# A change to a kernel

A Trainium2 kernel in Tile for eight cores. Each change is traced through the code before it is run; then its result is given, and at the end why.

## The inputs

From the reference program:

~~~python
kernel_name = 'mk_sandwich_d1_jaxref_r8_e312d3'
~~~

The reference program's inputs, by name, type and shape, before any split over the cores:

~~~text
L0_attn_x: bfloat16 [16, 256, 128]
L0_attn_W_qkv: bfloat16 [128, 384]
L0_attn_b_qkv: bfloat16 [384]
L0_attn_W_out: bfloat16 [128, 128]
L0_attn_b_out: bfloat16 [128]
L0_ffn_Wfc_s: bfloat16 [128, 512]
L0_ffn_bfc_s: bfloat16 [512]
L0_ffn_Wproj_s: bfloat16 [512, 128]
L0_ffn_bproj_s: bfloat16 [128]
L0_ffn_Wr: bfloat16 [128, 8]
L0_ffn_Wfc: bfloat16 [8, 128, 512]
L0_ffn_bfc: bfloat16 [8, 512]
L0_ffn_Wproj: bfloat16 [8, 512, 128]
L0_ffn_bproj: bfloat16 [8, 128]
~~~

## The kernel

This version passes the check below.

~~~python
import math
import concourse.bass as bass
import concourse.tile as tile
from concourse import mybir
from concourse.kernels.custom_comms.operand import get_peer_info
from concourse.libnrt import PhysicalAddress, logical_to_physical_core_id
F32 = mybir.dt.float32
F16 = mybir.dt.float16
BF16 = mybir.dt.bfloat16
U32 = mybir.dt.uint32
ALU = mybir.AluOpType
ACT = mybir.ActivationFunctionType
P = 128
D = 128
NB = 2
NT = 4
H = 16
NE = 8
C = 4
HID = C * P
SCALE = 8 ** -0.5
CH = 64
def input_shard_spec():
    return {"L0_attn_x": (("core_a", "core_b", "hbm"), None, None)}
def kernel(tc, ins, outs):
    nc = tc.nc
    out = outs[0]
    x = ins["L0_attn_x"]
    with (
        tc.sbuf_pool(name="const", bufs=1) as cp,
        tc.sbuf_pool(name="wts", bufs=1) as wp,
        tc.sbuf_pool(name="act", bufs=1) as ap,
        tc.sbuf_pool(name="work", bufs=3) as wk,
        tc.psum_pool(name="ph", bufs=2) as ph,
        tc.psum_pool(name="pa", bufs=2) as pa,
        tc.psum_pool(name="py", bufs=2) as py,
    ):
        nc.scalar.preload_act_table_set("natural_log_exp_and_others")
        x_sb = ap.tile([P, NB, 2, D], BF16, name="x_sb")
        xr = x[:, :, :].rearrange("b (p j) d -> b p j d", j=2)
        wqkv = wp.tile([P, 3 * D], BF16, name="wqkv")
        brow = wp.tile([P, 3 * D], BF16, name="brow")
        borow = wp.tile([P, D], BF16, name="borow")
        nc.sync.dma_start(out=x_sb[:, 0, :, :], in_=xr[0])
        nc.scalar.dma_start(out=wqkv[:], in_=ins["L0_attn_W_qkv"][:, :])
        nc.sync.dma_start(out=x_sb[:, 1, :, :], in_=xr[1])
        def zero(t, eng=None):
            (eng or nc.vector).memset(t.bitcast(F32), 0.0)
        onesr = cp.tile([P, P], F16, name="onesr")
        zero(onesr[:])
        nc.vector.memset(onesr[0:1, :], 1.0)
        ident = cp.tile([P, P], F16, name="ident")
        zero(ident[:])
        zero(brow[:])
        hblk = cp.tile([P, H], F32, name="hblk")
        nc.vector.memset(hblk[:], 1.0)
        mask01 = cp.tile([P, CH], F16, name="mask01")
        nc.vector.memset(mask01[:], 1.0)
        negm = cp.tile([P, 8, CH], BF16, name="negm")
        zero(negm[:])
        zero(borow[:])
        zrow = cp.tile([1, HID], BF16, name="zrow")
        zero(zrow[:])
        nc.scalar.dma_start(out=brow[0:1, :], in_=ins["L0_attn_b_qkv"][None, :])
        wout = wp.tile([P, D], BF16, name="wout")
        nc.sync.dma_start(out=wout[:], in_=ins["L0_attn_W_out"][:, :])
        nc.sync.dma_start(out=borow[0:1, :], in_=ins["L0_attn_b_out"][None, :])
        wrr = wp.tile([P, 2, NE], BF16, name="wrr")
        nc.sync.dma_start(out=wrr[:, 0, :], in_=ins["L0_ffn_Wr"][:, :])
        nc.sync.dma_start(out=wrr[:, 1, :], in_=ins["L0_ffn_Wr"][P - 1:P, :].broadcast_to([P, NE]))
        wraw = wp.tile([P, 9, HID], BF16, name="wraw")
        wlast = wp.tile([P, 9, HID], BF16, name="wlast")
        wfc = [wp.tile([P, HID], F16, name=f"wfc{e}") for e in range(9)]
        wpj = wp.tile([P, 9, C, D], BF16, name="wpj")
        bpj = wp.tile([P, D], BF16, name="bpj")
        zero(bpj[:])
        L = P - 1
        nc.sync.dma_start(out=wlast[L:P, :, :], in_=zrow[:].unsqueeze(1).broadcast_to([1, 9, HID]))
        nc.sync.dma_start(out=wraw[L:P, 1:9, :], in_=ins["L0_ffn_bfc"][None, :, :])
        nc.sync.dma_start(out=wraw[L:P, 0, :], in_=ins["L0_ffn_bfc_s"][None, :])
        for lo, hi in ((0, 2), (2, 5), (5, 8)):
            n = hi - lo
            nc.sync.dma_start(out=wraw[0:L, lo + 1:hi + 1, :], in_=ins["L0_ffn_Wfc"][lo:hi, 0:L, :].rearrange("e k h -> k e h"))
            nc.sync.dma_start(out=wlast[0:L, lo + 1:hi + 1, :],
                              in_=ins["L0_ffn_Wfc"][lo:hi, L:P, :].rearrange("e k h -> k e h").broadcast_to([L, n, HID]))
            nc.sync.dma_start(out=wpj[:, lo + 1:hi + 1, :, :],
                              in_=ins["L0_ffn_Wproj"][lo:hi, :, :].rearrange("e (p c) d -> p e c d", c=C))
        nc.sync.dma_start(out=wraw[0:L, 0, :], in_=ins["L0_ffn_Wfc_s"][0:L, :])
        nc.sync.dma_start(out=wlast[0:L, 0, :], in_=ins["L0_ffn_Wfc_s"][L:P, :].broadcast_to([L, HID]))
        nc.sync.dma_start(out=wpj[:, 0, :, :], in_=ins["L0_ffn_Wproj_s"][:, :].rearrange("(p c) d -> p c d", c=C))
        nc.sync.dma_start(out=bpj[1:9, :], in_=ins["L0_ffn_bproj"][:, :])
        nc.sync.dma_start(out=bpj[0:1, :], in_=ins["L0_ffn_bproj_s"][None, :])
        nc.gpsimd.affine_select(out=ident[:], in_=ident[:], compare_op=ALU.not_equal, fill=1.0, base=0,
                                pattern=[[-1, P]], channel_multiplier=1)
        epsc = cp.tile([P, 1], F32, name="epsc")
        nc.vector.memset(epsc[:], 1e-5)
        lnc = cp.tile([P, 1], F32, name="lnc")
        nc.vector.memset(lnc[:], math.log(2.0 / D))
        for c in range(2):
            sl = slice(c * CH, (c + 1) * CH)
            nc.gpsimd.affine_select(out=negm[sl, :, :], in_=negm[sl, :, :], compare_op=ALU.is_ge, fill=-1.0e30, base=0,
                                    pattern=[[0, 8], [1, CH]], channel_multiplier=-1)
        nc.gpsimd.affine_select(out=hblk[:], in_=hblk[:], compare_op=ALU.is_ge, fill=0.0, base=0,
                                pattern=[[-8, H]], channel_multiplier=1)
        nc.gpsimd.affine_select(out=hblk[:], in_=hblk[:], compare_op=ALU.is_ge, fill=0.0, base=7,
                                pattern=[[8, H]], channel_multiplier=-1)
        for c in range(2):
            sl = slice(c * CH, (c + 1) * CH)
            nc.gpsimd.affine_select(out=mask01[sl, :], in_=mask01[sl, :], compare_op=ALU.is_ge, fill=0.0, base=0,
                                    pattern=[[1, CH]], channel_multiplier=-1)
        hsel = cp.tile([P, 4], F32, name="hsel")
        identb = cp.tile([P, P], BF16, name="identb")
        vflat = [ap.tile([P, 2 * H * 2 * 9], F16, name=f"vblk{b}") for b in range(NB)]
        vblk = [v[:].rearrange("p (i h c e) -> p i h c e", i=2, h=H, c=2) for v in vflat]
        for b in range(NB):
            zero(vflat[b][:])
            for c in range(2):
                nc.gpsimd.memset(vblk[b][c * CH:(c + 1) * CH, :, :, c, 8:9], 1.0)
        iota8 = cp.tile([P, NE], F32, name="iota8")
        nc.gpsimd.iota(iota8[:], pattern=[[1, NE]], base=0, channel_multiplier=0,
                       allow_small_or_imprecise_dtypes=True)
        neghalf = cp.tile([P, NT], F32, name="neghalf")
        nc.gpsimd.memset(neghalf[:], -0.5)
        gate = [ap.tile([P, 2, 9], F32, name=f"gate{b}") for b in range(NB)]
        gh = [ap.tile([P, 2, P], F16, name=f"gh{b}") for b in range(NB)]
        for b in range(NB):
            nc.gpsimd.memset(gate[b][:], 1.0)
            zero(gh[b][:], nc.gpsimd)
        def rsqrt_pool(dst, var):
            ve = wk.tile([P, 2], F32, name="ve")
            n = var.shape[1]
            nc.vector.tensor_scalar(out=ve[:, 0:n], in0=var, scalar1=1e-5, scalar2=None, op0=ALU.add)
            nc.gpsimd.tensor_tensor(out=dst, in0=ve[:, 0:n], in1=neghalf[:, 0:n], op=ALU.pow)
        def rsqrt_act(dst, var):
            n = var.shape[1]
            lnv = wk.tile([P, 2], F32, name="lnv")
            nc.scalar.activation(lnv[:, 0:n], var, ACT.Ln, bias=epsc[:])
            nc.scalar.activation(dst, lnv[:, 0:n], ACT.Exp, scale=-0.5)
        wqs = cp.tile([P, D], F16, name="wqs")
        bqs = cp.tile([P, D], F16, name="bqs")
        def scale_wq():
            nc.vector.tensor_scalar(out=wqs[:], in0=wqkv[:, 0:D], scalar1=SCALE, scalar2=None, op0=ALU.mult)
        def scale_bq():
            nc.vector.tensor_scalar(out=bqs[:], in0=brow[:, 0:D], scalar1=SCALE, scalar2=None, op0=ALU.mult)
        x1 = [[ap.tile([P, D], F32, name=f"x1_{b}{i}") for i in range(2)] for b in range(NB)]
        xf = [[ap.tile([P, D], F16, name=f"xf{b}{i}") for i in range(2)] for b in range(NB)]
        for b in range(NB):
            for i in range(2):
                nc.vector.memset(xf[b][i][:, D - 1:D], 1.0)
        xfT = [ap.tile([P, 2 * P], F16, name=f"xfT{b}") for b in range(NB)]
        acc = [[ap.tile([P, D], F32, name=f"acc{b}{i}") for i in range(2)] for b in range(NB)]
        out0 = ap.tile([P, 2, D], BF16, name="out0")
        out1 = ap.tile([P, 2, D], BF16, name="out1")
        wr = wp.tile([P, NE], F16, name="wr")
        S = [dict() for _ in range(NB)]
        def gather(cc, sem, dst, src):
            for arm in tc.SwitchCoreId([mybir.EngineType.Pool]):
                rank = arm.logical % 8
                first = arm.logical - rank
                at = [PhysicalAddress.from_phys(logical_to_physical_core_id(first + r, arm.node_id_4), node_id=arm.node_id_4)
                      for r in range(8)]
                if rank == 0:
                    cc.wait_entry_barrier(synchronizes=[dst[:]])
                    arrivals = sum(bin(get_peer_info(at[r], at[0]).peer_dma_mask).count("1") for r in range(1, 8))
                    cc.wait_inc(sem, arrivals, acquire=[dst[:]])
                else:
                    to = get_peer_info(at[rank], at[0])
                    cc.remote_dma(dst[:, rank, :], src, remote_sem=sem, pid=to.peer_pid, routing_id=to.peer_routing_id,
                                  dma_engine_mask=to.peer_dma_mask)
        hgs = {}
        ones2 = onesr[:].unsqueeze(1).broadcast_to([P, 2, P])
        def warm(n, pool, tag):
            w = pool.tile([P, 4, P], F32, name=tag)
            for _ in range(n):
                nc.tensor.matmul(w[:], lhsT=onesr[:], rhs=onesr[:].unsqueeze(1).broadcast_to([P, 4, P]), start=True, stop=True)
        def warm_s(b, n):
            for _ in range(n):
                nc.tensor.matmul(S[b]["ko"][:, 288:512], lhsT=onesr[:], rhs=ones2[:, :, 0:112], start=False, stop=True, skip_group_check=True)
        def warm_o(b, n):
            for _ in range(n):
                nc.tensor.matmul(S[b]["ko"][:, 0:256], lhsT=onesr[:], rhs=ones2, start=True, stop=True, skip_group_check=True)
        def ln1_bn(b, i):
            if i == 0:
                S[b]["mv"] = wk.tile([P, 2, 2], F32, name="mv")
                S[b]["rs"] = wk.tile([P, 2], F32, name="rs")
                S[b]["st1"] = [wk.tile([P, 6], F32, name="st", bufs=8) for _ in range(2)]
            nc.vector.bn_stats(out=S[b]["st1"][i][:], in_=x_sb[:, b, i, :])
        def ln1_fin(b):
            for i in range(2):
                nc.vector.bn_aggr(out=S[b]["mv"][:, i, :], in_=S[b]["st1"][i][:])
            rsqrt_act(S[b]["rs"][:], S[b]["mv"][:, :, 1])
        def ln1_apply(b):
            mv, rs = S[b]["mv"], S[b]["rs"]
            xn = wk.tile([P, 2, D], F16, name="xn", bufs=2)
            if b == 0:
                S[1]["tp2"] = S[0]["tp2"] = pa.tile([P, NB, 2, P], F16, name="a")
            tp = S[b]["tp2"][:, b, :, :]
            for i in range(2):
                nc.vector.tensor_scalar(out=xn[:, i, :], in0=x_sb[:, b, i, :], scalar1=mv[:, i, 0:1], scalar2=rs[:, i:i + 1],
                                        op0=ALU.subtract, op1=ALU.mult)
                nc.tensor.transpose(tp[:, i, :], xn[:, i, :], ident[:])
            S[b]["tp"] = tp
        def xnt(b, copy):
            xnT = wk.tile([P, 256], F16, name="xnT", bufs=2)
            copy(xnT[:].rearrange("k (p j) -> k j p", j=2), S[b]["tp"])
            S[b]["xnT"] = xnT
        def q_bias(b, q_ps, k_ps, one_bank):
            nc.tensor.matmul(k_ps, lhsT=brow[:, D:2 * D], rhs=ones2, start=True, stop=False, skip_group_check=True)
            nc.tensor.matmul(q_ps, lhsT=bqs[:], rhs=ones2, start=not one_bank, stop=False, skip_group_check=True)
            S[b]["qk"] = [q_ps, k_ps]
        def v_bias(b, v_ps):
            nc.tensor.matmul(v_ps[:], lhsT=onesr[:], rhs=brow[:, 2 * D:3 * D].unsqueeze(1).broadcast_to([P, 2, D]),
                             start=True, stop=False, skip_group_check=True)
            S[b]["v"] = v_ps
        def qk(b):
            xnT, qk_ps = S[b]["xnT"], S[b]["qk"]
            nc.tensor.matmul(qk_ps[0], lhsT=wqs[:], rhs=xnT[:], start=False, stop=True, skip_group_check=True)
            nc.tensor.matmul(qk_ps[1], lhsT=wqkv[:, D:2 * D], rhs=xnT[:], start=False, stop=True, skip_group_check=True)
        def expj(b, j):
            ee = wk.tile([P, 256], F16, name="eej", bufs=2)
            nc.scalar.activation(ee[:], S[b]["qk"][j], ACT.Exp)
            S[b].setdefault("ee", {})[j] = ee[:]
        def expf(b, both):
            ee = wk.tile([P, 2, 256], F16, name="ee", bufs=1)
            nc.scalar.activation(ee[:], both, ACT.Exp)
            S[b]["ee"] = [ee[:, j, :] for j in range(2)]
            S[b]["eef"] = ee[:]
        def vmm(b):
            xnT, v_ps = S[b]["xnT"], S[b]["v"]
            for i in range(2):
                nc.tensor.matmul(v_ps[:, i, :], lhsT=xnT[:, i * P:(i + 1) * P], rhs=wqkv[:, 2 * D:3 * D],
                                 start=False, stop=True, skip_group_check=True)
        def vev(b, c, copy):
            sl = slice(c * CH, (c + 1) * CH)
            copy(vblk[b][sl, :, :, c, 0:8], S[b]["v"][sl, :, :].rearrange("p i (h e) -> p i h e", h=H))
        def ee_min(ee):
            nc.vector.tensor_scalar(out=ee, in0=ee, scalar1=1.0, scalar2=1e-4, op0=ALU.min, op1=ALU.add)
        def feat(b, j):
            nm = "qk"[j] + "T"
            dst = ap.tile([P, 256], F16, name=f"{nm}{b}")
            S[b][nm] = dst
            nc.vector.scalar_tensor_tensor(out=dst[:], in0=S[b]["qk"][j], scalar=1.0001, in1=S[b]["ee"][j],
                                           op0=ALU.add, op1=ALU.max)
        def qx_new(b):
            S[b]["qx"] = ap.tile([P, 4, 256], F16, name=f"qx{b}")
        def qxa(b, j):
            nc.scalar.activation(S[b]["qx"][:, j, :], S[b]["qT"][:], ACT.Copy, scale=hsel[:, j:j + 1])
        def qxv(b, j):
            nc.vector.tensor_scalar(out=S[b]["qx"][:, j, :], in0=S[b]["qT"][:], scalar1=hsel[:, j:j + 1], scalar2=None, op0=ALU.mult)
        def kt(b):
            ko = py.tile([P, 512], F32, name="y")
            S[b]["ko"] = ko
            S[b]["o"] = ko[:, 0:288].rearrange("p (h c e) -> p h c e", h=H, c=2)
            ktp = ko[:, 384:512].bitcast(F16).rearrange("p (i n) -> p i n", i=2)
            for i in range(2):
                nc.tensor.transpose(ktp[:, i, :], S[b]["kT"][:, i * P:(i + 1) * P], ident[:])
            S[b]["ktp"] = ktp
        def ktev(b):
            ktok = ap.tile([P, 2, P], F16, name=f"ktok{b}")
            nc.vector.tensor_copy(ktok[:], S[b]["ktp"])
            S[b]["ktok"] = ktok
        def sc_mask(b):
            S[b]["PT"] = wk.tile([P, 2, H, CH], F16, name="PT", bufs=2)
            s1 = ph.tile([P, 2, 2, 4, CH], F32, name="h")
            s0 = ph.tile([P, 2, 2, 4, CH], F32, name="h")
            S[b]["s"] = [s0[:, 0, :, :, :], s0[:, 1, :, :, :], s1[:, 0, :, :, :], s1[:, 1, :, :, :]]
            S[b]["s1"] = s1
            for r in (2, 3, 1):
                nc.tensor.matmul(S[b]["s"][r], lhsT=identb[:], rhs=negm[:], start=True, stop=False, skip_group_check=True)
        def sc(b):
            kT, qx, sps = S[b]["kT"], S[b]["qx"], S[b]["s"]
            for i in range(2):
                for c in range(2):
                    for r in range(4):
                        t0 = i * P + c * CH
                        nc.tensor.matmul(sps[r][c * CH:(c + 1) * CH, i, :, :],
                                         lhsT=kT[32 * r:32 * r + 32, t0:t0 + CH],
                                         rhs=qx[32 * r:32 * r + 32, :, t0:t0 + CH],
                                         start=(r == 0 and i == 0), stop=(i == 1), skip_group_check=True)
        def relu2(b):
            nc.scalar.activation(S[b]["PT"][:, :, 8:16, :].rearrange("p i (r j) q -> p i r (j q)", r=2),
                                 S[b]["s1"][:].rearrange("p r i j q -> p i r (j q)"), ACT.Relu)
        def relu(b, r):
            nc.scalar.activation(S[b]["PT"][:, :, 4 * r:4 * r + 4, :], S[b]["s"][r], ACT.Relu)
        def relu_r(b, r):
            nc.scalar.activation(S[b]["PT"][:, :, 4 * r:4 * r + 4, :], S[b]["s"][r], ACT.Relu)
        def relu_i(b, r, i, eng):
            dst, src = S[b]["PT"][:, i, 4 * r:4 * r + 4, :], S[b]["s"][r][:, i, :, :]
            if eng is nc.scalar:
                nc.scalar.activation(dst, src, ACT.Relu)
            else:
                nc.vector.tensor_scalar(out=dst, in0=src, scalar1=0.0, scalar2=None, op0=ALU.max)
        def relu_v(b, r):
            nc.vector.tensor_scalar(out=S[b]["PT"][:, :, 4 * r:4 * r + 4, :], in0=S[b]["s"][r], scalar1=0.0, scalar2=None,
                                    op0=ALU.max)
        def maskv(b):
            nc.vector.tensor_tensor(out=S[b]["PT"][:, :, 0:4, :], in0=S[b]["s"][0],
                                    in1=mask01[:].unsqueeze(1).unsqueeze(1).broadcast_to([P, 2, 4, CH]), op=ALU.mult)
        def states(b):
            ktok = S[b]["ktok"]
            st_ps = py.tile([P, 3, H, 9], F32, name="y")
            plan = [[(0, 0)], [(0, 0), (0, 1)], [(0, 0), (0, 1), (1, 0)]]
            for g, parts in enumerate(plan):
                for n, (i, c) in enumerate(parts):
                    nc.tensor.matmul(st_ps[:, g, :, :], lhsT=ktok[:, i, :], rhs=vblk[b][:, i, :, c, :],
                                     start=(n == 0), stop=(n == len(parts) - 1), skip_group_check=True)
            S[b]["st"] = st_ps
        def stm(b):
            t = wk.tile([P, 3, H, 9], F16, name="stm")
            nc.vector.tensor_tensor(out=t[:], in0=S[b]["st"][:],
                                    in1=hblk[:].unsqueeze(1).unsqueeze(3).broadcast_to([P, 3, H, 9]), op=ALU.mult)
            S[b]["stm"] = t
        def ao(b, spans, first=False):
            PT, o_ps = S[b]["PT"], S[b]["o"]
            for lo, hi in spans:
                for i in range(2):
                    for h in range(lo, hi):
                        nc.tensor.matmul(o_ps[i * CH:(i + 1) * CH, h, :, :], lhsT=PT[:, i, h, :], rhs=vblk[b][:, i, h, :, :],
                                         start=(first and h == lo), stop=False, skip_group_check=True)
                first = False
        def ao_states(b):
            qT, st, o_ps = S[b]["qT"], S[b]["stm"], S[b]["o"]
            for i in range(2):
                for c in range(2):
                    g = 2 * i + c
                    if g == 0:
                        continue
                    nc.tensor.matmul(o_ps[i * CH:(i + 1) * CH, :, c, :], lhsT=qT[:, g * CH:(g + 1) * CH], rhs=st[:, g - 1, :, :],
                                     start=False, stop=(c == 1), skip_group_check=True)
        def nrm_add(b):
            S[b]["rec"] = wk.tile([P, H, 2], F32, name="rec")
            nc.vector.tensor_scalar(out=S[b]["rec"][:], in0=S[b]["o"][:, :, :, 8], scalar1=1e-6, scalar2=None, op0=ALU.add)
        def nrm_rec(b):
            nc.vector.reciprocal(out=S[b]["rec"][:], in_=S[b]["rec"][:])
        def nrm1(b):
            nrm_add(b)
            nrm_rec(b)
        def nrm2(b):
            o_sb = wk.tile([P, 2, H, 8], F16, name="o_sb")
            nc.vector.tensor_tensor(out=o_sb[:].rearrange("p c h e -> p h c e"), in0=S[b]["o"][:, :, :, 0:8],
                                    in1=S[b]["rec"][:].unsqueeze(3).broadcast_to([P, H, 2, 8]), op=ALU.mult)
            S[b]["osb"] = o_sb
        def tpo(b):
            o_sb = S[b]["osb"]
            tp = S[b]["ktp"]
            for c in range(2):
                nc.tensor.transpose(tp[:, c, :], o_sb[:, c, :, :].rearrange("p h e -> p (h e)"), ident[:])
            S[b]["tpo"] = tp
        def yp_bias(b):
            y_ps = pa.tile([P, 2, D], F32, name="a")
            nc.tensor.matmul(y_ps[:], lhsT=onesr[:], rhs=borow[:].unsqueeze(1).broadcast_to([P, 2, D]), start=True, stop=False,
                             skip_group_check=True)
            S[b]["yp"] = y_ps
        def ot(b, copy):
            oT = wk.tile([P, 2, 2, CH], F16, name="oT")
            copy(oT[:].rearrange("p i c q -> p c i q"), S[b]["tpo"].rearrange("p c (i q) -> p c i q", i=2))
            S[b]["oT"] = oT
        def wo(b):
            oT, y_ps = S[b]["oT"], S[b]["yp"]
            oTj = oT[:].rearrange("p i c q -> p (i c q)").rearrange("p (n j) -> p j n", j=2)
            for i in range(2):
                nc.tensor.matmul(y_ps[:, i, :], lhsT=oTj[:, i, :], rhs=wout[:], start=False, stop=True, skip_group_check=True)
        def pair(b, m, r):
            mv = wk.tile([P, 2, 2], F32, name="mvp", bufs=4)
            rs = wk.tile([P, 2], F32, name="rsp", bufs=4)
            S[b][m] = [mv[:, i, :] for i in range(2)]
            S[b][m + "t"] = mv
            S[b][r] = [rs[:, i:i + 1] for i in range(2)]
            S[b][r + "t"] = rs
            return mv, rs
        lnp = {}
        def ln_bn(b, m, i, src):
            if i == 0:
                lnp[b, m] = [wk.tile([P, 6], F32, name="st", bufs=8) for _ in range(2)]
            nc.vector.bn_stats(out=lnp[b, m][i][:], in_=src)
        def ln_fin(b, m, r, rsqrt):
            mv, rs = pair(b, m, r)
            for i in range(2):
                nc.vector.bn_aggr(out=mv[:, i, :], in_=lnp[b, m][i][:])
            rsqrt(rs[:], mv[:, :, 1])
        def ln_joint(b, src, m, r, rsqrt=rsqrt_pool):
            for i in range(2):
                ln_bn(b, m, i, src(i))
            ln_fin(b, m, r, rsqrt)
        def vx_eps(b):
            S[b]["vxe"] = ap.tile([P, 2], F32, name=f"vxe{b}")
            nc.vector.tensor_scalar(out=S[b]["vxe"][:], in0=S[b]["mv"][:, :, 1], scalar1=1e-5, scalar2=None, op0=ALU.add)
        def cov(b, i):
            if i == 0:
                S[b]["cov"] = wk.tile([P, 2], F32, name="cov")
            junk = wk.tile([P, D], F32, name="prod", bufs=2)
            nc.vector.scalar_tensor_tensor(out=junk[:], in0=x_sb[:, b, i, :], scalar=S[b]["mv"][:, i, 0:1],
                                           in1=S[b]["yp"][:, i, :], op0=ALU.subtract, op1=ALU.mult,
                                           accum_out=S[b]["cov"][:, i:i + 1])
        def rsqrt_act2(dst, var):
            lnv = wk.tile([P, 2], F32, name="lnv")
            nc.scalar.activation(lnv[:], var, ACT.Ln, bias=epsc[:])
            nc.scalar.activation(dst, lnv[:], ACT.Exp, scale=-0.5)
            S[0]["rs2"] = wk.tile([P, 2], F32, name="rs2", bufs=1)
            nc.scalar.activation(S[0]["rs2"][:], lnv[:], ACT.Exp, scale=-0.5, bias=lnc[:])
        def vy_half(b):
            S[b]["vy"] = wk.tile([P, 2], F32, name="vy")
            nc.vector.tensor_scalar(out=S[b]["vy"][:], in0=S[b]["mvbt"][:, :, 1], scalar1=D / 2.0, scalar2=None, op0=ALU.mult)
        def x1_w2(b):
            S[b]["w"] = [wk.tile([P, 1], F32, name="w", bufs=4) for _ in range(2)]
            for i in range(2):
                nc.vector.scalar_tensor_tensor(out=S[b]["w"][i][:], in0=S[b]["vy"][:, i:i + 1], scalar=S[b]["rb"][i],
                                               in1=S[b]["cov"][:, i:i + 1], op0=ALU.mult, op1=ALU.add)
        def x1_rs_act(b):
            S[b]["rc"], lnv = [], [wk.tile([P, 1], F32, name="lnv1") for _ in range(2)]
            for i in range(2):
                nc.scalar.activation(lnv[i][:], S[b]["w"][i][:], ACT.Ln, bias=S[b]["vxe"][:, i:i + 1],
                                     scale=S[b]["rs2"][:, i:i + 1])
            for i in range(2):
                rc = wk.tile([P, 1], F32, name="rc1", bufs=4)
                nc.scalar.activation(rc[:], lnv[i][:], ACT.Exp, scale=-0.5)
                S[b]["rc"].append(rc[:])
        def x1_rs_pool(b):
            S[b]["rs2"] = wk.tile([P, 2], F32, name="rs2b", bufs=1)
            nc.vector.tensor_scalar(out=S[b]["rs2"][:], in0=S[b]["rbt"][:], scalar1=2.0 / D, scalar2=None, op0=ALU.mult)
            ve = wk.tile([P, 2], F32, name="ve1")
            for i in range(2):
                nc.vector.scalar_tensor_tensor(out=ve[:, i:i + 1], in0=S[b]["w"][i][:], scalar=S[b]["rs2"][:, i:i + 1],
                                               in1=S[b]["vxe"][:, i:i + 1], op0=ALU.mult, op1=ALU.add)
            rc = wk.tile([P, 2], F32, name="rc2", bufs=1)
            nc.gpsimd.tensor_tensor(out=rc[:], in0=ve[:], in1=neghalf[:, 0:2], op=ALU.pow)
            S[b]["rc"] = [rc[:, i:i + 1] for i in range(2)]
        def x1_mean(b):
            S[b]["mc"] = [wk.tile([P, 1], F32, name="mc", bufs=4) for _ in range(2)]
            for i in range(2):
                nc.vector.scalar_tensor_tensor(out=S[b]["mc"][i][:], in0=S[b]["mvb"][i][:, 0:1], scalar=S[b]["rb"][i],
                                               in1=S[b]["mv"][:, i, 0:1], op0=ALU.mult, op1=ALU.add)
        def x1_add(b, i):
            nc.vector.scalar_tensor_tensor(out=x1[b][i][:], in0=S[b]["yp"][:, i, :], scalar=S[b]["rb"][i],
                                           in1=x_sb[:, b, i, :], op0=ALU.mult, op1=ALU.add)
        def xf_apply(b, i):
            nc.vector.tensor_scalar(out=xf[b][i][:, 0:D - 1], in0=x1[b][i][:, 0:D - 1], scalar1=S[b]["mc"][i][:],
                                    scalar2=S[b]["rc"][i], op0=ALU.subtract, op1=ALU.mult)
        def xf_tr(b, i):
            if i == 0:
                S[b]["tpx"] = pa.tile([P, 2 * P], F16, name="a")
            nc.tensor.transpose(S[b]["tpx"][:, i * P:(i + 1) * P], xf[b][i][:], ident[:])
        def xf_ev(b, copy):
            copy(xfT[b][:], S[b]["tpx"][:])
        def x1_fix(b):
            for i in range(2):
                cm = wk.tile([P, 1], F32, name="cm")
                nc.gpsimd.tensor_tensor(out=cm[:], in0=S[b]["mvb"][i][:, 0:1], in1=S[b]["rb"][i], op=ALU.mult)
                nc.gpsimd.tensor_scalar(out=x1[b][i][:], in0=x1[b][i][:], scalar1=cm[:], scalar2=0.0,
                                        op0=ALU.subtract, op1=ALU.add)
        def logits(b):
            lg = pa.tile([P, 2, NE], F32, name="a")
            for i in range(2):
                nc.tensor.matmul(lg[:, i, :], lhsT=xfT[b][:, i * P:(i + 1) * P], rhs=wr[:], start=True, stop=True)
            S[b]["lg"] = lg
        def route_max(b):
            S[b]["mx"] = wk.tile([P, 2, NE], F32, name="mx")
            for i in range(2):
                nc.vector.max(out=S[b]["mx"][:, i, :], in_=S[b]["lg"][:, i, :])
        def route_ix(b):
            S[b]["ix"] = wk.tile([P, 2, NE], U32, name="ix")
            for i in range(2):
                nc.vector.max_index(out=S[b]["ix"][:, i, :], in_max=S[b]["mx"][:, i, :], in_values=S[b]["lg"][:, i, :])
        def route_dd(b):
            S[b]["dd"] = wk.tile([P, 2], F32, name="dd")
            mx = S[b]["mx"]
            nc.vector.tensor_tensor(out=S[b]["dd"][:], in0=mx[:, :, 0], in1=mx[:, :, 1], op=ALU.subtract)
        def route_ixf(b):
            S[b]["ixf"] = wk.tile([P, 2, 2], F32, name="ixf")
            nc.vector.tensor_copy(S[b]["ixf"][:], S[b]["ix"][:, :, 0:2])
        def route1(b):
            route_max(b)
            route_ix(b)
            route_dd(b)
            route_ixf(b)
        def tanh(b):
            th = wk.tile([P, 2], F32, name="th")
            nc.scalar.activation(th[:], S[b]["dd"][:], ACT.Tanh, scale=0.5)
            S[b]["th"] = th
        def route2(b):
            ixf = S[b]["ixf"]
            oh = wk.tile([P, 2, 2, NE], F32, name="oh")
            nc.vector.tensor_tensor(out=oh[:], in0=iota8[:].unsqueeze(1).unsqueeze(1).broadcast_to([P, 2, 2, NE]),
                                    in1=ixf[:].rearrange("p i k -> p k i").unsqueeze(3).broadcast_to([P, 2, 2, NE]),
                                    op=ALU.is_equal)
            nc.vector.tensor_scalar(out=oh[:], in0=oh[:], scalar1=0.5, scalar2=None, op0=ALU.mult)
            sm = wk.tile([P, 2, NE], F32, name="sm")
            df = wk.tile([P, 2, NE], F32, name="df")
            nc.vector.tensor_tensor(out=df[:], in0=oh[:, 0, :, :], in1=oh[:, 1, :, :], op=ALU.subtract)
            nc.vector.tensor_tensor(out=sm[:], in0=oh[:, 0, :, :], in1=oh[:, 1, :, :], op=ALU.add)
            S[b].update(df=df, sm=sm)
        def route3(b):
            df, sm, th = S[b]["df"], S[b]["sm"], S[b]["th"]
            for i in range(2):
                nc.vector.scalar_tensor_tensor(out=gate[b][:, i, 1:9], in0=df[:, i, :], scalar=th[:, i:i + 1], in1=sm[:, i, :],
                                               op0=ALU.mult, op1=ALU.add)
        gTs = {}
        def gate_h(b):
            nc.gpsimd.tensor_copy(gh[b][:, :, 0:9], gate[b][:])
        def gate_tr(b):
            S[b]["gtp"] = pa.tile([P, 2, P], F16, name="a")
            for i in range(2):
                nc.tensor.transpose(S[b]["gtp"][:, i, :], gh[b][:, i, :], ident[:])
        def gate_ev(b, copy):
            gTs[b] = wk.tile([P, 2, P], F16, name="gT", bufs=2)
            copy(gTs[b][:], S[b]["gtp"][:])
        def cols(u):
            return slice(0, 256) if u[2] is None else slice(u[2] * P, (u[2] + 1) * P)
        def fc(u):
            e, b, t = u
            h_ps = ph.tile([P, C, 256], F32, name="h")
            for c in range(C):
                wsl = wfc[e][:].rearrange("p (q c) -> p c q", c=C)[:, c, :]
                nc.tensor.matmul(h_ps[:, c, cols(u)], lhsT=wsl, rhs=xfT[b][:, cols(u)], start=True, stop=True)
            hgs[u] = h_ps
        def act(u):
            hg = wk.tile([P, C, 256], F16, name="hg", bufs=5)
            nc.scalar.activation(hg[:, :, cols(u)], hgs[u][:, :, cols(u)], ACT.Gelu_apprx_tanh)
            hgs[u] = hg
        yps = {}
        def tiles_of(u):
            return list(range(2)) if u[2] is None else [u[2]]
        def proj(u, spare=False):
            e, b, t = u
            hg = hgs.pop(u)
            tiles = tiles_of(u)
            y_ps = pa.tile([P, 2, D], F32, name="a") if spare else py.tile([P, 2, D], F32, name="y")
            for i in tiles:
                if e == 0:
                    nc.tensor.matmul(y_ps[:, i, :], lhsT=gTs[b][:, i, :], rhs=bpj[:], start=(i == tiles[0]), stop=False,
                                     skip_group_check=True)
                for c in range(C):
                    nc.tensor.matmul(y_ps[:, i, :], lhsT=hg[:, c, i * P:(i + 1) * P], rhs=wpj[:, e, c, :],
                                     start=(e != 0 and c == 0 and i == tiles[0]), stop=(c == C - 1), skip_group_check=True)
            yps[u] = y_ps
        def accum(u, i):
            e, b, t = u
            y_ps = yps[u]
            if e == 1:
                nc.vector.tensor_scalar(out=acc[b][i][:], in0=y_ps[:, i, :], scalar1=gate[b][:, i, e:e + 1], scalar2=None,
                                        op0=ALU.mult)
            else:
                nc.vector.scalar_tensor_tensor(out=acc[b][i][:], in0=y_ps[:, i, :], scalar=gate[b][:, i, e:e + 1],
                                               in1=acc[b][i][:], op0=ALU.mult, op1=ALU.add)
        def f_center(b, i):
            nc.vector.tensor_scalar(out=acc[b][i][:], in0=acc[b][i][:], scalar1=S[b]["mvd"][i][:, 0:1], scalar2=None,
                                    op0=ALU.subtract)
        def f_out(b, i, dst):
            nc.vector.scalar_tensor_tensor(out=dst, in0=acc[b][i][:], scalar=S[b]["rd"][i], in1=x1[b][i][:], op0=ALU.mult,
                                           op1=ALU.add)
        fst = {}
        def f_bn(b, i):
            fst[i] = wk.tile([P, 6], F32, name="st", bufs=8)
            nc.vector.bn_stats(out=fst[i][:], in_=acc[b][i][:])
        def f_fin(b, i):
            mv = wk.tile([P, 2], F32, name="mvc", bufs=4)
            rd = wk.tile([P, 1], F32, name="rc", bufs=4)
            S[b].setdefault("mvd", {})[i] = mv[:]
            S[b].setdefault("rd", {})[i] = rd[:]
            nc.vector.bn_aggr(out=mv[:], in_=fst[i][:])
            rsqrt_act(rd[:], mv[:, 1:2])
        def back_tables():
            nc.scalar.preload_act_table_set("natural_log_exp_and_others")
        def switch_tables(rc):
            junk = wk.tile([P, 1], F32, name="junk")
            nc.scalar.activation(junk[:], rc, ACT.Gelu_apprx_tanh)
        every0 = ap.tile([P, 8, 2 * D], BF16, name="every0")
        every1 = ap.tile([P, 8, 2 * D], BF16, name="every1")
        outr = out[:, :, :].rearrange("(r b) (p j) d -> b p r (j d)", b=NB, j=2)
        nc.gpsimd.memset(every1[:].rearrange("p r f -> p (r f)").bitcast(F32), 0.0)
        units = [(e, b, None) for b in range(NB) for e in (1, 2, 3, 4, 5, 6, 7, 8, 0)][:-2]
        units += [(e, 1, i) for i in range(2) for e in (8, 0)]
        for e in list(range(1, 9)) + [0]:
            nc.gpsimd.tensor_tensor(out=wfc[e][:], in0=wraw[:, e, :], in1=wlast[:, e, :], op=ALU.subtract)
        ET = mybir.EngineType
        with tc.manual_schedule(engines={ET.PE, ET.DVE, ET.Activation}):
            V, A = nc.vector.tensor_copy, nc.scalar.copy
            warm(6, ph, "h")
            ln1_bn(0, 0)
            ln1_bn(0, 1)
            ln1_fin(0)
            scale_wq()
            ln1_bn(1, 0)
            scale_bq()
            nc.vector.tensor_copy(identb[:], ident[:])
            q0 = ph.tile([P, 256], F32, name="h")
            k0 = ph.tile([P, 256], F32, name="h")
            q_bias(0, q0[:], k0[:], False)
            ln1_apply(0)
            v0 = py.tile([P, 2, D], F32, name="y")
            v1 = pa.tile([P, 2, D], F32, name="a")
            v_bias(0, v0[:])
            v_bias(1, v1[:])
            ln1_bn(1, 1)
            ln1_fin(1)
            xnt(0, V)
            nc.vector.tensor_reduce(out=hsel[:], in_=hblk[:].rearrange("p (r j) -> p j r", r=4),
                                    axis=mybir.AxisListType.X, op=ALU.add)
            qk(0)
            expj(0, 0)
            expj(0, 1)
            ln1_apply(1)
            vmm(0)
            xnt(1, A)
            ee_min(S[0]["ee"][0])
            feat(0, 0)
            qx_new(0)
            ee_min(S[0]["ee"][1])
            qxa(0, 0)
            qxa(0, 1)
            qxv(0, 2)
            feat(0, 1)
            qxv(0, 3)
            qk1 = pa.tile([P, 2, 256], F32, name="a")
            q_bias(1, qk1[:, 0, :], qk1[:, 1, :], True)
            qk(1)
            expf(1, qk1[:])
            vev(0, 0, V)
            vev(0, 1, A)
            sc_mask(0)
            kt(0)
            sc(0)
            vmm(1)
            ktev(0)
            ee_min(S[1]["eef"])
            relu2(0)
            maskv(0)
            relu_i(0, 1, 0, nc.vector)
            relu_i(0, 1, 1, nc.scalar)
            states(0)
            stm(0)
            feat(1, 0)
            warm_o(0, 2)
            ao(0, ((8, 16), (0, 4), (4, 8)), True)
            ao_states(0)
            vev(1, 0, A)
            vev(1, 1, A)
            nrm1(0)
            nrm2(0)
            feat(1, 1)
            qx_new(1)
            for j in range(4):
                qxa(1, j)
            sc_mask(1)
            yp_bias(0)
            tpo(0)
            ot(0, V)
            kt(1)
            sc(1)
            wo(0)
            ktev(1)
            vx_eps(0)
            relu2(1)
            for i in range(2):
                ln_bn(0, "mvb", i, S[0]["yp"][:, i, :])
            ln_fin(0, "mvb", "rb", rsqrt_act2)
            cov(0, 0)
            cov(0, 1)
            vy_half(0)
            x1_w2(0)
            x1_rs_act(0)
            x1_add(0, 0)
            x1_add(0, 1)
            x1_mean(0)
            relu_r(1, 1)
            switch_tables(S[0]["rc"][1])
            states(1)
            warm_o(1, 7)
            xf_apply(0, 0)
            xf_tr(0, 0)
            xf_apply(0, 1)
            warm_o(1, 1)
            xf_tr(0, 1)
            xf_ev(0, V)
            warm_o(1, 2)
            x1_fix(0)
            nc.vector.tensor_tensor(out=wr[:], in0=wrr[:, 0, :], in1=wrr[:, 1, :], op=ALU.subtract)
            maskv(1)
            stm(1)
            vx_eps(1)
            fc(units[0])
            act(units[0])
            logits(0)
            ao(1, ((8, 16), (4, 8), (0, 4)), True)
            ao_states(1)
            fc(units[1])
            route_max(0)
            route_ix(0)
            route_dd(0)
            nrm_add(1)
            route_ixf(0)
            nrm_rec(1)
            tanh(0)
            act(units[1])
            nrm2(1)
            route2(0)
            route3(0)
            U = units
            mid = {
                0: lambda: (yp_bias(1), tpo(1), ot(1, V)),
                3: lambda: gate_tr(0),
                4: lambda: gate_ev(0, A),
                5: lambda: (xf_tr(1, 0), xf_tr(1, 1), xf_ev(1, A)),
                6: lambda: logits(1),
                9: lambda: tanh(1),
                12: lambda: gate_tr(1),
                13: lambda: gate_ev(1, A),
            }
            def accs(n, between=()):
                accum(U[n], 0)
                for f in between:
                    f()
                accum(U[n], 1)
            yp1 = lambda i: S[1]["yp"][:, i, :]
            dve = {
                0: lambda: (gate_h(0), accum(U[0], 0), wo(1), ln_bn(1, "mvb", 0, yp1(0)), ln_bn(1, "mvb", 1, yp1(1)),
                            ln_fin(1, "mvb", "rb", rsqrt_pool), cov(1, 0), cov(1, 1), vy_half(1),
                            accum(U[0], 1), x1_w2(1), x1_rs_pool(1)),
                1: lambda: (accs(1), x1_add(1, 0), x1_add(1, 1), x1_mean(1)),
                2: lambda: accs(2, [lambda: (xf_apply(1, 0), xf_apply(1, 1), x1_fix(1))]),
                7: lambda: (accs(7), route1(1)),
                8: lambda: (accs(8), route2(1)),
                9: lambda: (route3(1), accs(9), gate_h(1)),
                10: lambda: (accs(10, [lambda: (ln_bn(0, "mvd", 0, acc[0][0][:]), ln_bn(0, "mvd", 1, acc[0][1][:]))]),
                             ln_fin(0, "mvd", "rd", rsqrt_pool)),
                11: lambda: accs(11, [lambda: (f_center(0, 0), f_center(0, 1))]),
                12: lambda: accs(12, [lambda: (f_out(0, 0, out0[:, 0, :]), f_out(0, 1, out0[:, 1, :]))]),
            }
            ahead = {n: [n + 2] for n in range(18)}
            ahead[15], ahead[16], ahead[17] = [17, 18], [19], []
            def slot(n):
                for k, m in enumerate(ahead.get(n, [])):
                    fc(U[m])
                    if k == 0 and n in mid:
                        mid[n]()
                    act(U[m])
                if n == 16:
                    back_tables()
                proj(U[n], n in (17, 19))
                if n < 16:
                    dve[n]() if n in dve else accs(n)
            for n in range(13):
                slot(n)
            with tc.collective(replica_groups=[list(range(8))], shared_outs=[every0[:], every1[:]], sems=2) as cc:
                cc.remote_dma_broadcast_einops(every0[:], out0[:].rearrange("p t d -> p (t d)"), remote_sem=cc.sems[0],
                                               repeat="R p f -> S p R f")
                cc.wait_inc(cc.sems[0], 16, acquire=[every0[:]])
                nc.sync.dma_start(out=outr[0], in_=every0[:])
                for n in range(13, 20):
                    slot(n)
                accum(U[16], 0)
                accum(U[17], 0)
                accum(U[18], 1)
                f_bn(1, 0)
                accum(U[19], 1)
                f_fin(1, 0)
                f_bn(1, 1)
                f_center(1, 0)
                f_fin(1, 1)
                f_out(1, 0, out1[:, 0, :])
                f_center(1, 1)
                f_out(1, 1, out1[:, 1, :])
                gather(cc, cc.sems[1], every1, out1[:].rearrange("p t d -> p (t d)"))
                nc.sync.dma_start(out=outr[1][:, 1:8, :], in_=every1[:, 1:8, :])
                nc.scalar.dma_start(out=outr[1][:, 0, :], in_=out1[:].rearrange("p t d -> p (t d)"))
~~~

## The check

Each version is built for the chip and then run in the instruction-level simulator with its race detector on. The run must end, and the outputs must be finite and agree with the reference within bounds. A version can fail by a data race, a semaphore race, a deadlock, NaN or inf, wrong values, a read of memory that it has not written, or a refusal by the build. The simulator fills memory that was never written with NaN and refuses most reads of bytes that still belong to an earlier tile. Tile gives a tile its slot at its first write; tiles of one tag take their slots in the order in which the code first writes them, while other ready work may be reordered; a deadlock over slots is found when the kernel is built.

## Change 1, to the kernel above

~~~diff
--- before.py
+++ after.py
@@ -119,6 +119,9 @@
         iota8 = cp.tile([P, NE], F32, name="iota8")
         nc.gpsimd.iota(iota8[:], pattern=[[1, NE]], base=0, channel_multiplier=0,
                        allow_small_or_imprecise_dtypes=True)
+        pm = cp.tile([P, 2, 2], F32, name="pm")
+        nc.gpsimd.memset(pm[:, 0, :], 0.5)
+        nc.gpsimd.memset(pm[:, 1, :], -0.5)
         neghalf = cp.tile([P, NT], F32, name="neghalf")
         nc.gpsimd.memset(neghalf[:], -0.5)
         gate = [ap.tile([P, 2, 9], F32, name=f"gate{b}") for b in range(NB)]
@@ -401,40 +404,42 @@
         def vy_half(b):
             S[b]["vy"] = wk.tile([P, 2], F32, name="vy")
             nc.vector.tensor_scalar(out=S[b]["vy"][:], in0=S[b]["mvbt"][:, :, 1], scalar1=D / 2.0, scalar2=None, op0=ALU.mult)
+        def tt(eng, name, in0, in1, op):
+            t = wk.tile([P, 2], F32, name=name)
+            eng.tensor_tensor(out=t[:], in0=in0, in1=in1, op=op)
+            return t[:]
         def x1_w2(b):
-            S[b]["w"] = [wk.tile([P, 1], F32, name="w", bufs=4) for _ in range(2)]
-            for i in range(2):
-                nc.vector.scalar_tensor_tensor(out=S[b]["w"][i][:], in0=S[b]["vy"][:, i:i + 1], scalar=S[b]["rb"][i],
-                                               in1=S[b]["cov"][:, i:i + 1], op0=ALU.mult, op1=ALU.add)
+            t = tt(nc.vector, "xt", S[b]["vy"][:], S[b]["rbt"][:], ALU.mult)
+            S[b]["w"] = tt(nc.vector, "xw", t, S[b]["cov"][:], ALU.add)
+        def cov2(b):
+            S[b]["c2"] = wk.tile([P, 2], F32, name="c2")
+            nc.vector.tensor_scalar(out=S[b]["c2"][:], in0=S[b]["cov"][:], scalar1=2.0 / D, scalar2=None, op0=ALU.mult)
         def x1_rs_act(b):
             S[b]["rc"], lnv = [], [wk.tile([P, 1], F32, name="lnv1") for _ in range(2)]
             for i in range(2):
-                nc.scalar.activation(lnv[i][:], S[b]["w"][i][:], ACT.Ln, bias=S[b]["vxe"][:, i:i + 1],
+                nc.scalar.activation(lnv[i][:], S[b]["w"][:, i:i + 1], ACT.Ln, bias=S[b]["vxe"][:, i:i + 1],
                                      scale=S[b]["rs2"][:, i:i + 1])
             for i in range(2):
                 rc = wk.tile([P, 1], F32, name="rc1", bufs=4)
                 nc.scalar.activation(rc[:], lnv[i][:], ACT.Exp, scale=-0.5)
                 S[b]["rc"].append(rc[:])
         def x1_rs_pool(b):
-            S[b]["rs2"] = wk.tile([P, 2], F32, name="rs2b", bufs=1)
-            nc.vector.tensor_scalar(out=S[b]["rs2"][:], in0=S[b]["rbt"][:], scalar1=2.0 / D, scalar2=None, op0=ALU.mult)
-            ve = wk.tile([P, 2], F32, name="ve1")
-            for i in range(2):
-                nc.vector.scalar_tensor_tensor(out=ve[:, i:i + 1], in0=S[b]["w"][i][:], scalar=S[b]["rs2"][:, i:i + 1],
-                                               in1=S[b]["vxe"][:, i:i + 1], op0=ALU.mult, op1=ALU.add)
+            g, rs = nc.gpsimd, S[b]["rbt"][:]
+            w = tt(g, "pw", tt(g, "pt", S[b]["mvbt"][:, :, 1], rs, ALU.mult), S[b]["c2"][:], ALU.add)
+            ve = tt(g, "pv", tt(g, "pu", w, rs, ALU.mult), S[b]["vxe"][:], ALU.add)
             rc = wk.tile([P, 2], F32, name="rc2", bufs=1)
-            nc.gpsimd.tensor_tensor(out=rc[:], in0=ve[:], in1=neghalf[:, 0:2], op=ALU.pow)
+            g.tensor_tensor(out=rc[:], in0=ve, in1=neghalf[:, 0:2], op=ALU.pow)
             S[b]["rc"] = [rc[:, i:i + 1] for i in range(2)]
         def x1_mean(b):
-            S[b]["mc"] = [wk.tile([P, 1], F32, name="mc", bufs=4) for _ in range(2)]
-            for i in range(2):
-                nc.vector.scalar_tensor_tensor(out=S[b]["mc"][i][:], in0=S[b]["mvb"][i][:, 0:1], scalar=S[b]["rb"][i],
-                                               in1=S[b]["mv"][:, i, 0:1], op0=ALU.mult, op1=ALU.add)
+            cm = wk.tile([P, 2], F32, name="cm", bufs=2)
+            nc.vector.tensor_tensor(out=cm[:], in0=S[b]["mvbt"][:, :, 0], in1=S[b]["rbt"][:], op=ALU.mult)
+            mc = tt(nc.vector, "mc", cm[:], S[b]["mv"][:, :, 0], ALU.add)
+            S[b]["cm"], S[b]["mc"] = cm, [mc[:, i:i + 1] for i in range(2)]
         def x1_add(b, i):
             nc.vector.scalar_tensor_tensor(out=x1[b][i][:], in0=S[b]["yp"][:, i, :], scalar=S[b]["rb"][i],
                                            in1=x_sb[:, b, i, :], op0=ALU.mult, op1=ALU.add)
         def xf_apply(b, i):
-            nc.vector.tensor_scalar(out=xf[b][i][:, 0:D - 1], in0=x1[b][i][:, 0:D - 1], scalar1=S[b]["mc"][i][:],
+            nc.vector.tensor_scalar(out=xf[b][i][:, 0:D - 1], in0=x1[b][i][:, 0:D - 1], scalar1=S[b]["mc"][i],
                                     scalar2=S[b]["rc"][i], op0=ALU.subtract, op1=ALU.mult)
         def xf_tr(b, i):
             if i == 0:
@@ -444,9 +449,7 @@
             copy(xfT[b][:], S[b]["tpx"][:])
         def x1_fix(b):
             for i in range(2):
-                cm = wk.tile([P, 1], F32, name="cm")
-                nc.gpsimd.tensor_tensor(out=cm[:], in0=S[b]["mvb"][i][:, 0:1], in1=S[b]["rb"][i], op=ALU.mult)
-                nc.gpsimd.tensor_scalar(out=x1[b][i][:], in0=x1[b][i][:], scalar1=cm[:], scalar2=0.0,
+                nc.gpsimd.tensor_scalar(out=x1[b][i][:], in0=x1[b][i][:], scalar1=S[b]["cm"][:, i:i + 1], scalar2=0.0,
                                         op0=ALU.subtract, op1=ALU.add)
         def logits(b):
             lg = pa.tile([P, 2, NE], F32, name="a")
@@ -478,22 +481,16 @@
             nc.scalar.activation(th[:], S[b]["dd"][:], ACT.Tanh, scale=0.5)
             S[b]["th"] = th
         def route2(b):
-            ixf = S[b]["ixf"]
+            ixf, th = S[b]["ixf"], S[b]["th"]
             oh = wk.tile([P, 2, 2, NE], F32, name="oh")
-            nc.vector.tensor_tensor(out=oh[:], in0=iota8[:].unsqueeze(1).unsqueeze(1).broadcast_to([P, 2, 2, NE]),
+            nc.gpsimd.tensor_tensor(out=oh[:], in0=iota8[:].unsqueeze(1).unsqueeze(1).broadcast_to([P, 2, 2, NE]),
                                     in1=ixf[:].rearrange("p i k -> p k i").unsqueeze(3).broadcast_to([P, 2, 2, NE]),
                                     op=ALU.is_equal)
-            nc.vector.tensor_scalar(out=oh[:], in0=oh[:], scalar1=0.5, scalar2=None, op0=ALU.mult)
-            sm = wk.tile([P, 2, NE], F32, name="sm")
-            df = wk.tile([P, 2, NE], F32, name="df")
-            nc.vector.tensor_tensor(out=df[:], in0=oh[:, 0, :, :], in1=oh[:, 1, :, :], op=ALU.subtract)
-            nc.vector.tensor_tensor(out=sm[:], in0=oh[:, 0, :, :], in1=oh[:, 1, :, :], op=ALU.add)
-            S[b].update(df=df, sm=sm)
-        def route3(b):
-            df, sm, th = S[b]["df"], S[b]["sm"], S[b]["th"]
-            for i in range(2):
-                nc.vector.scalar_tensor_tensor(out=gate[b][:, i, 1:9], in0=df[:, i, :], scalar=th[:, i:i + 1], in1=sm[:, i, :],
-                                               op0=ALU.mult, op1=ALU.add)
+            ab = wk.tile([P, 2, 2], F32, name="ab")
+            nc.gpsimd.tensor_tensor(out=ab[:], in0=S[b]["th"][:].unsqueeze(1).broadcast_to([P, 2, 2]), in1=pm[:], op=ALU.mult)
+            nc.gpsimd.tensor_scalar(out=ab[:], in0=ab[:], scalar1=0.5, scalar2=None, op0=ALU.add)
+            nc.gpsimd.tensor_tensor(out=oh[:], in0=oh[:], in1=ab[:].unsqueeze(3).broadcast_to([P, 2, 2, NE]), op=ALU.mult)
+            nc.gpsimd.tensor_tensor(out=gate[b][:, :, 1:9], in0=oh[:, 0, :, :], in1=oh[:, 1, :, :], op=ALU.add)
         gTs = {}
         def gate_h(b):
             nc.gpsimd.tensor_copy(gh[b][:, :, 0:9], gate[b][:])
@@ -570,11 +567,13 @@
         nc.gpsimd.memset(every1[:].rearrange("p r f -> p (r f)").bitcast(F32), 0.0)
         units = [(e, b, None) for b in range(NB) for e in (1, 2, 3, 4, 5, 6, 7, 8, 0)][:-2]
         units += [(e, 1, i) for i in range(2) for e in (8, 0)]
-        for e in list(range(1, 9)) + [0]:
+        def wprep(e):
             nc.gpsimd.tensor_tensor(out=wfc[e][:], in0=wraw[:, e, :], in1=wlast[:, e, :], op=ALU.subtract)
         ET = mybir.EngineType
-        with tc.manual_schedule(engines={ET.PE, ET.DVE, ET.Activation}):
+        with tc.manual_schedule(engines={ET.PE, ET.DVE, ET.Activation, ET.Pool}):
             V, A = nc.vector.tensor_copy, nc.scalar.copy
+            for e in range(1, 6):
+                wprep(e)
             warm(6, ph, "h")
             ln1_bn(0, 0)
             ln1_bn(0, 1)
@@ -650,6 +649,7 @@
             wo(0)
             ktev(1)
             vx_eps(0)
+            vx_eps(1)
             relu2(1)
             for i in range(2):
                 ln_bn(0, "mvb", i, S[0]["yp"][:, i, :])
@@ -673,11 +673,11 @@
             xf_tr(0, 1)
             xf_ev(0, V)
             warm_o(1, 2)
-            x1_fix(0)
+            for e in (6, 7, 8):
+                wprep(e)
             nc.vector.tensor_tensor(out=wr[:], in0=wrr[:, 0, :], in1=wrr[:, 1, :], op=ALU.subtract)
             maskv(1)
             stm(1)
-            vx_eps(1)
             fc(units[0])
             act(units[0])
             logits(0)
@@ -694,7 +694,7 @@
             act(units[1])
             nrm2(1)
             route2(0)
-            route3(0)
+            wprep(0)
             U = units
             mid = {
                 0: lambda: (yp_bias(1), tpo(1), ot(1, V)),
@@ -713,14 +713,12 @@
                 accum(U[n], 1)
             yp1 = lambda i: S[1]["yp"][:, i, :]
             dve = {
-                0: lambda: (gate_h(0), accum(U[0], 0), wo(1), ln_bn(1, "mvb", 0, yp1(0)), ln_bn(1, "mvb", 1, yp1(1)),
-                            ln_fin(1, "mvb", "rb", rsqrt_pool), cov(1, 0), cov(1, 1), vy_half(1),
-                            accum(U[0], 1), x1_w2(1), x1_rs_pool(1)),
+                0: lambda: (gate_h(0), accs(0), wo(1), ln_bn(1, "mvb", 0, yp1(0)), ln_bn(1, "mvb", 1, yp1(1)),
+                            ln_fin(1, "mvb", "rb", rsqrt_pool), cov(1, 0), cov(1, 1), cov2(1), x1_rs_pool(1)),
                 1: lambda: (accs(1), x1_add(1, 0), x1_add(1, 1), x1_mean(1)),
-                2: lambda: accs(2, [lambda: (xf_apply(1, 0), xf_apply(1, 1), x1_fix(1))]),
+                2: lambda: (accs(2), xf_apply(1, 0), xf_apply(1, 1), x1_fix(0), x1_fix(1)),
                 7: lambda: (accs(7), route1(1)),
-                8: lambda: (accs(8), route2(1)),
-                9: lambda: (route3(1), accs(9), gate_h(1)),
+                9: lambda: (route2(1), accs(9), gate_h(1)),
                 10: lambda: (accs(10, [lambda: (ln_bn(0, "mvd", 0, acc[0][0][:]), ln_bn(0, "mvd", 1, acc[0][1][:]))]),
                              ln_fin(0, "mvd", "rd", rsqrt_pool)),
                 11: lambda: accs(11, [lambda: (f_center(0, 0), f_center(0, 1))]),
~~~

### Trace

1. The diff in order.
 - `pm`: a new const tile [P,2,2] F32, two Pool memsets of 0.5 and -0.5.
 - `tt`: a helper making a [P,2] F32 `wk` tile (three slots) and one tensor_tensor. Names used: xt, xw, mc, pt, pw, pu, pv.
 - `x1_w2` becomes two DVE ops. `cov2` adds tile `c2`. `x1_rs_act` slices `w` by column.
 - `x1_rs_pool` becomes five Pool ops ending in `rc2`.
 - `x1_mean` makes `cm` (`bufs=2`) and `mc`. `xf_apply` and `x1_fix` read them.
 - `route2` moves to Pool and writes `gate` itself; `route3` goes; new tile `ab`.
 - `wprep` replaces the loop over `wfc`, called in three groups.
 - `manual_schedule` gains `ET.Pool`.
 - `vx_eps(1)` moves earlier; `x1_fix(0)` moves to slot 2.
 - `dve` entries 0, 2 and 9 change; entry 8 disappears.
 No PSUM tile, bank or semaphore call is edited.

2. Gate arithmetic. `pm[:, 0, :]` is 0.5 and `pm[:, 1, :]` is -0.5. `th` [P,2] unsqueezed at 1 is [P,k,i], so ab[k,i] = ±0.5·th[i], and the add gives 0.5 ± 0.5·th. `oh` is indexed [k,i,e], and `ab[:].unsqueeze(3)` matches k and i. The sum of oh[0]·ab[0] and oh[1]·ab[1] is oh0(0.5+0.5th)+oh1(0.5−0.5th). The old form was 0.5(oh0−oh1)·th+0.5(oh0+oh1), which is the same. The output `gate[b][:, :, 1:9]` is [P,2,8], matching. Column 0 keeps the memset 1.0.

3. Is `th` set when `route2` reads it? Batch 0: `tanh(0)` comes before `route2(0)` in the code. Batch 1: in `slot(9)` the loop runs `fc(U[11])`, then `mid[9]` = `tanh(1)`, then `act`, `proj(U[9])`, and only then `dve[9]`, which starts with `route2(1)`. `ixf` and `dd` come from `route1(1)` in `dve[7]`. U[9] is (1,1,None), the first unit of batch 1, and its accumulation follows `route2(1)`. Had `route2(1)` stayed at slot 8 it would have found no `th`; the move to 9 closes that.

4. The variance algebra. The old `ve` was (D/2·var·rb + cov)·(2/D·rb) + vxe. The new: pt = var·rb, pw = pt + c2 with c2 = cov·2/D, pu = pw·rb, pv = pu + vxe. These agree. Batch 1 no longer makes `vy` or `w`; their remaining readers, `x1_w2` and `x1_rs_act`, are called for batch 0 only. `cov2(1)` runs before `x1_rs_pool(1)`. `vx_eps(1)` reads `S[1]["mv"]`, filled by `ln1_fin(1)` far earlier. `neghalf[:, 0:2]` is set before the schedule.

5. Batch 0: xt = vy·rbt, xw = xt + cov, as before per column. `S[b]["w"]` is now an AP, and `[:, i:i + 1]` gives the [P,1] activation input. `rs2` for batch 0 still comes from `rsqrt_act2`.

6. Does deferring `x1_fix(0)` change a value read in between? `xf_apply(0, i)` reads x1 uncorrected and subtracts mc = mb·rb + mean(x), which is the mean of the uncorrected x1, in both versions. The next reader is `f_out(0, ...)` in `dve[12]`, after `x1_fix(0)` in `dve[2]`. For batch 1, `x1_fix(1)` follows both `xf_apply(1, ...)` calls in trace order, so the write-after-read is tracked.

7. `cm` has two slots and exactly two tiles, from `x1_mean(0)` and `x1_mean(1)`. The second is written in `dve[1]` while the first is still live until `dve[2]`; with one slot DVE would wait on a later Pool read. With `bufs=2` it does not wait. `mc` has three slots for two tiles. `oh` and `ab` have two tiles in three slots; xt, xw, c2, pt, pw, pu, pv and rc2 are each made once. No slot wait arises here.

8. Can a fixed Pool order deadlock? Pool order is: wprep 1–5; wprep 6–8; `route2(0)`; wprep 0; `gate_h(0)`; the pow of `ln_fin(1)`; `x1_rs_pool(1)`; `x1_fix(0)`, `x1_fix(1)`; `route2(1)`; `gate_h(1)`; the pow of `ln_fin(0)`; the collective. Each needs only results traced before it. `route2(0)` waits for ACT's `tanh(0)`, fed by `route_dd(0)` and `logits(0)`; that chain needs no later Pool work. `accum(U[0])` waits for `route2(0)`, `x1_add(1)` for the pow, `xf_apply(1)` for `rc2`: all earlier in Pool order. With fresh slots (step 7), code order is a consistent order of all four engines.

9. Are the `wfc` writes ahead of their reads? `fc(units[0])` and `fc(units[1])` use e=1 and 2, prepared first. The first e=6 read is `fc(U[5])` in slot 3, the first e=0 read is `fc(U[8])` in slot 6; wprep 6–8 and wprep(0) are traced before slot 0. All nine tiles are written once.

10. PSUM slots. In `dve[0]`, `accs(0)` now precedes the `yp` statistics. Tag "a" still holds `yp1` until `x1_add(1)` in `dve[1]`, and the next "a" tile, `gtp`, comes at `mid[3]`. Tag "y": proj(1) needs the bank of `ko` of batch 1, whose last reader is `ot(1, V)` in `mid[0]`, before it on DVE; proj(2) needs `accs(0)`, now complete earlier. No new cycle.

11. Slot 8 lost its `dve` entry. `dve[n]() if n in dve else accs(n)` then runs `accs(8)`, so no accumulation is lost. Entries 0 and 2 each run both halves through `accs`.

12. Pool operands. The Trainium skill's PSUM page says GpSimd cannot access PSUM. `ixf`, `th`, `iota8`, `oh`, `mvbt`, `rbt`, `c2`, `vxe`, `cm` and `x1` are all SBUF tiles. Everything starts at partition 0 with 128 partitions, so each Q7 core reads only its own partitions. The GPSIMD page's warning on consecutive Pool instructions concerns partitions another core wrote, which does not occur. Whether Pool accepts `is_equal` and a single-op `tensor_scalar` (the earlier Pool call carried an `op1`) is not stated by the Trainium skill; no printed line rejects them. This remains the residual build risk.

13. The collective. `remote_dma_broadcast_einops`, `wait_inc(cc.sems[0], 16, ...)` and then `gather` now sit in Pool's code order. Every core issues its broadcast before waiting, and rank 0's wait on `sems[1]` follows. Slots 13–19 and the tail use no Pool op (`f_fin` uses `rsqrt_act`), so a blocked Pool holds up no local producer of `out1`. Semaphore counts and senders are untouched. How the builder treats `SwitchCoreId` under a fixed Pool order is not in the printed lines.

14. Weighing. The riskiest new access is `x1_fix(0)` reading `cm` of batch 0 after `x1_mean(1)` has written its own; `bufs=2` closes it. The fixed Pool order is acyclic, the algebra matches, and every moved read has an earlier writer. The remaining risk is a build refusal of a Pool op form. The forecast is a pass.

Verdict before the run: it passes the check (chance of passing: 85 in 100).

### Result

The version was refused by the build.

~~~text
AssertionError: tensor_tensor on nc.gpsimd: is_equal with in0 dt.float32, in1 dt.float32 and out dt.float32 has no Pool-engine datapath: with a floating-point out the Pool engine runs only pow, or add, subtract and mult on floating-point inputs (neuron-cc: NCC_IBIR766 "the Pool engine only supports pow/add/subtract/mult for float TensorTensor", or NCC_IXCG966 / NCC_IXCG083 when in0 is a 32- or 64-bit integer); use nc.vector.tensor_tensor
~~~

## Trying a fix

The message refuses a `tensor_tensor` on `nc.gpsimd`: `is_equal` with in0, in1 and out all float32 has no Pool datapath, which with a float out runs only pow, add, subtract and mult. Change 1 moved the first line of `route2` there: it compares `iota8` with `ixf` and writes `oh`, all F32. Step 12 left this form open as a build risk. The other Pool `tensor_tensor` calls use mult, add, subtract or pow on float inputs, so the slip stands at this one place. A repair can put this `tensor_tensor` comparison on an engine that has it. The message names `nc.vector`, which ran this very line before; the `ab` arithmetic and the `gate` write can stay on Pool.

~~~diff
--- before.py
+++ after.py
@@ -484,5 +484,5 @@
             ixf, th = S[b]["ixf"], S[b]["th"]
             oh = wk.tile([P, 2, 2, NE], F32, name="oh")
-            nc.gpsimd.tensor_tensor(out=oh[:], in0=iota8[:].unsqueeze(1).unsqueeze(1).broadcast_to([P, 2, 2, NE]),
+            nc.vector.tensor_tensor(out=oh[:], in0=iota8[:].unsqueeze(1).unsqueeze(1).broadcast_to([P, 2, 2, NE]),
                                     in1=ixf[:].rearrange("p i k -> p k i").unsqueeze(3).broadcast_to([P, 2, 2, NE]),
                                     op=ALU.is_equal)
~~~

The comparison returns to the engine that ran it in the passing kernel. Its input `ixf` is written earlier in DVE order, and both `oh` tiles have fresh slots, so Pool's multiply waits only for an earlier DVE write and no cycle arises. What the first refusal may have hidden is the single-op Pool `tensor_scalar` on `ab`, or the collective's `SwitchCoreId` arms under a fixed Pool order. Neither is contradicted by a printed line, so a pass is likely. Chance of passing: 82 in 100.

The patched version passed the check.

The run confirms that the compare on `nc.vector` clears the refusal and that no second fault was behind it; the patched version was not run on a chip. The patch cures the fault and gives up only Pool as the engine of that one instruction. The forecast's "waits only for an earlier DVE write" is too narrow: the multiply also reads `ab`, which Pool makes from ACT's `th`.

## Why change 1 failed

The deciding rule comes from the message: the Pool engine has a datapath for only a few ALU ops in a `tensor_tensor` with a floating-point output, and a compare is not one of them. It is a rule of the build, so no schedule, slot or value is involved. Before the change, the choice of `nc.vector` for the compare in `route2` protected it.

On a chip. The build refuses this version, so no program exists and nothing reaches a chip.

The trace in hindsight. Step 12 went wrong. It reached the exact spot, raising the question "Whether Pool accepts `is_equal` and a single-op `tensor_scalar`", then left it as a residual risk because "no printed line rejects them". Step 14 forecast a pass on that basis. Memory space and partitions were checked, but the op itself was not tested against any positive evidence.

The printed code gave a warning sign. In the kernel before the change, the Pool `tensor_tensor` calls use `pow`, `mult` and `subtract` only, while the `is_equal` compare stands on `nc.vector`. The comparisons on Pool there are `compare_op` arguments of `affine_select`, a different instruction. That does not prove the rule, which the message supplies, but it made this one of the two op and engine pairs without a precedent there among the float `tensor_tensor` calls; the other, `add`, is allowed by the message.

The doubt about the single-op `tensor_scalar` was unfounded: the patched version still runs `nc.gpsimd.tensor_scalar` with only `op0=ALU.add`, and it passed. Step 3's reading of `th` holds. Step 13 wrongly treats `cc.wait_inc` as a wait in Pool's order: by default the call only declares the coming count and holds no engine, and this core's later accesses of the buffers in `acquire=` wait for it. The refusal does not turn on this.

To carry over. When a change moves a float `tensor_tensor` to `nc.gpsimd`, check its ALU op as well as its operands: by the message, with a floating-point out Pool runs only `pow`, or add, subtract and mult on floating-point inputs, so a compare such as `is_equal` is refused.
